# A change to a kernel

A Trainium2 kernel in raw Bass. Each change is traced through the code before it is run; then its result is given, and at the end why.

## The inputs

From the reference program:

~~~python
kernel_name = 'mk_adaln_d1_jaxref_r4_22f9aa'
~~~

The reference program's inputs, by name, type and shape:

~~~text
L0_attn_x: float32 [2, 1024, 512]
L0_attn_Wq: float32 [512, 512]
L0_attn_Wk: float32 [32, 512]
L0_attn_Wv: float32 [32, 512]
L0_attn_Wo: float32 [512, 512]
L0_attn_w_pre: float32 [512]
L0_attn_w_qn: float32 [32]
L0_attn_w_kn: float32 [32]
L0_ffn_router_weight: float32 [64, 512]
L0_ffn_e_bias: float32 [64]
L0_ffn_w_gate: float32 [64, 512, 176]
L0_ffn_w_up: float32 [64, 512, 176]
L0_ffn_w_down: float32 [64, 176, 512]
L0_ffn_sh_gate: float32 [512, 176]
L0_ffn_sh_up: float32 [512, 176]
L0_ffn_sh_down: float32 [176, 512]
L0_c: float32 [2, 512]
L0_wmod: float32 [512, 3072]
~~~

## The kernel

This version passes the check below. Parts that the changes do not touch are left out, as marked.

~~~python
import concourse.bass as bass
from concourse import mybir
from contextlib import ExitStack
B, S, D = 2, 1024, 512
H, HD = 16, 32
P = 128
NTOK = B * S
TPB = S // P
NT = NTOK // P
KC = D // P
GH = 4
NG = H // GH
E, EI, TOPK, GROUPS, TOPG = 64, 176, 8, 8, 4
CAP = 2 * 1024 * TOPK // E
HALVES = CAP // P
# ... lines 16 to 19 left out
IA = 112
IB = EI - IA
# ... lines 22 to 28 left out
CW = 256
CT = CW // P
CPB = S // CW
NCHUNK = NTOK // CW
QK = 3 * HD + 2
# ... lines 34 to 41 stand in the diff
C_COS = P
C_SIN = C_COS + TPB * HD
C_EROW = C_SIN + TPB * HD
# ... lines 45 to 47 left out
def build_program(nc, x, c_t, wmod, wq_t, wkv_t, wo_t, w_pre, w_qn, w_kn, router_t, e_bias,
# ... lines 49 to 56 left out
    ctx = ExitStack()
    with ctx:
        def sem(name):
            return ctx.enter_context(nc.semaphore(name))
        def sb(where, name, shape, dt=f32):
            return where.enter_context(nc.sbuf_tensor(name, shape, dt))
        xres = sb(ctx, "xres", [P, NT, D])
        con = sb(ctx, "con", [P, NCONST])
        mods = sb(ctx, "mods", [P, 3, B, D])
        mcol = sb(ctx, "mcol", [P, 2, KC, B])
        ident_b = sb(ctx, "ident_b", [P, P], bf16)
        bias_b = sb(ctx, "bias_b", [P, P], bf16)
        upper_b = sb(ctx, "upper_b", [P, P], bf16)
        ones_b = sb(ctx, "ones_b", [P, P], bf16)
        ones = sb(ctx, "ones", [P, HD])
        mhalf = sb(ctx, "mhalf", [P, NT + 1])
        tokid = sb(ctx, "tokid", [P, NT], i32)
        ebias = sb(ctx, "ebias", [P, E])
        wkq = sb(ctx, "wkq", [P, HD])
        rw = sb(ctx, "rw", [P, KC, E])
        wo = sb(ctx, "wo", [P, KC, D])
# ... lines 78 to 98 stand in the diff
        ct_s = sb(pre, "ct_s", [P, KC, B])
        gate_t = sb(pre, "gate_t", [B, D])
# ... lines 101 to 106 left out
        silu_c = sb(pre, "silu_c", [P, KC, B])
        st = sb(pre, "st", [P, NT, 6])
# ... lines 109 to 114 stand in the diff
        score = sb(att, "score", [P, RT, E])
        biased = sb(att, "biased", [P, RT, E])
        hi4 = sb(att, "hi4", [P, RG, 4])
        lo4 = sb(att, "lo4", [P, RG, 4])
        hi2 = sb(att, "hi2", [P, RG, 2])
# ... lines 120 to 143 left out
        v_sb = sb(att, "v_sb", [P, B, TPB, HD])
        sums_s = sb(att, "sums_s", [P, 2, CW])
        scratch = sb(att, "scratch", [P, D])
        st2 = sb(att, "st2", [P, 2, 6])
        mv2 = sb(att, "mv2", [P, 2, 2])
        ve2 = sb(att, "ve2", [P, 2])
        rstd2 = sb(att, "rstd2", [P, 2])
# ... lines 151 to 154 left out
        rr = sb(att, "rr", [P, H + 1])
# ... lines 156 to 194 left out
        ps = ctx.enter_context(nc.psum_tensor("ps", [P, 8, 512], f32))
        def pair(n):
            return ps[:, 2 * n:2 * n + 2, :]
        ga, sbias, cscale = (mods[:, n, :, :] for n in range(3))
        ident = con[:, C_ID:C_ID + P]
# ... lines 200 to 204 left out
        s_mod_in = sem("s_mod_in")
        s_rows_in = [sem(f"s_rows_in{k}") for k in range(2)]
        s_small = sem("s_small")
        s_x = [sem(f"s_x{b}") for b in range(B)]
        s_slot_init = sem("s_slot_init")
        s_init = sem("s_init")
        s_weights = sem("s_weights")
        s_h2_out = [sem(f"s_h2_out{p}") for p in range(2)]
        s_wts, s_wts_out = sem("s_wts"), sem("s_wts_out")
        s_slot = sem("s_slot")
        s_slots_in = sem("s_slots_in")
        s_sh_w = sem("s_sh_w")
        s_wu = [sem(f"s_wu{p}") for p in range(2)]
        s_wd = [sem(f"s_wd{p}") for p in range(2)]
        s_xg = [sem(f"s_xg{r}") for r in range(RING)]
        s_eg = [sem(f"s_eg{r}") for r in range(RING)]
        s_added = [sem(f"s_added{p}") for p in range(2)]
        s_acc_a = [sem(f"s_acc_a{c}") for c in range(NF)]
        s_acc_b = [sem(f"s_acc_b{c}") for c in range(NF)]
        s_out = sem("s_out")
        s_silu, s_mod, s_modv, s_ready = (sem(n) for n in ("s_silu", "s_mod", "s_modv", "s_ready"))
        s_zero = sem("s_zero")
        s_rows, s_rows_out, s_gates = sem("s_rows"), sem("s_rows_out"), sem("s_gates")
        (s_var, s_rstd, s_xn, s_xT, s_hT, s_q, s_qk, s_square, s_rope, s_ms, s_rr, s_parts, s_pack, s_packT, s_mm,
         s_max, s_nmax, s_st, s_qT) = (sem("s_" + n) for n in (
# ... lines 230 to 235 stand in the diff
         s_pay) = (sem("s_" + n) for n in (
             "oss", "oms", "orstd", "at", "atd", "var2", "rstd2", "h2", "h2t", "h2T", "lg", "ex", "sel", "pos",
             "pay"))
        s_T, s_xa, s_xd, s_gu, s_act, s_hidden, s_hh, s_hid, s_dn, s_ya, s_yd = (sem("s_e" + n) for n in (
            "T", "xa", "xd", "gu", "act", "hidden", "hh", "hid", "dn", "ya", "yd"))
        s_guh, s_gul, s_dh, s_dl, s_shh, s_shl = (sem("s_" + n) for n in (
            "guh", "gul", "dh", "dl", "shh", "shl"))
        s_fin = sem("s_fin")
        s_yfree = sem("s_yfree")
        s_step = sem("s_step")
        def hold(eng, semaphore, value):
            eng.wait_ge(semaphore, value)
            eng.sem_inc(s_step, 1)
        def accumulator(e):
            return e % 2 if e < E - SERIAL else 1
        def adds_before(e, a):
            return sum(accumulator(k) == a for k in range(e))
        def xtile(t):
            return xres[:, t, :]
# ... lines 255 to 270 stand in the diff
        def keys(q):
            return CT * (q % CPB + 1)
        def steps_before(q):
            return sum(NG * keys(k) for k in range(q))
        def steps_at(m, lag=0):
            found = []
            for q in range(NCHUNK):
                start = (CT * q + CT) * H + OFFSET + lag
                for n in range(NG * keys(q)):
                    if start + n * CT * H // (NG * keys(q)) == m:
                        found.append((q, n // keys(q), n % keys(q)))
            return found
        def step_of(q, g, kt):
# ... lines 284 to 289 stand in the diff
            return ps[:, S_BANK + n % 2, :].rearrange("p (a k) -> p a k", a=2)
        SLOTTED = 16 * RT * TOPK
        ROUTE_AT = [(RT * r + 8) * H + 6 for r in range(NR)]
        FILL_AT = [(RT * r + 9) * H + 8 for r in range(NR)]
        block = ctx.enter_context(nc.Block())
        @block.sync
        def _(sp):
# ... lines 297 to 300 left out
            def load_x(c):
                sp.dma_start(xres[:, XT * c:XT * c + XT, :], xv[:, XT * c:XT * c + XT, :])\
                  .then_inc(s_x[c * XT // TPB], 16)
            for c in range(TPB // XT):
# ... lines 305 to 315 left out
            for b in range(B):
                sp.dma_start(mods[:, :, b, :], rows_dram[b, 0:3 * D].rearrange("(n d) -> n d", d=D).unsqueeze(0)
                             .to_broadcast([P, 3, D])).then_inc(s_gates, 16)
# ... lines 319 to 324 left out
            sp.dma_start(h2_dram[NTOK:NTOK + EXTRA, :].rearrange("(t p) n -> p t n", p=P),
                         zeros[:, 0:D + E].unsqueeze(1).to_broadcast([P, EXTRA // P, D + E])).then_inc(s_init, 16)
            for p in range(2):
                sp.dma_start(acc_dram[p].rearrange("(t p) n -> p t n", p=P),
                             zeros[:, 0:D].unsqueeze(1).to_broadcast([P, (NTOK + EXTRA) // P, D])).then_inc(s_init, 16)
            for t in range(NT):
                sp.wait_ge(s_h2, t + 1)
# ... lines 332 to 349 left out
            for n in range(NSH):
                if n == RING:
                    sp.wait_ge(s_pay, NR)
                    for b in range(B):
                        sp.dma_start(gb[:, b, :], rows_dram[b, 3 * D:4 * D].unsqueeze(0).to_broadcast([P, D])).then_inc(s_gb, 16)
# ... lines 355 to 378 left out
        def _(pool):
            def inv_sqrt(dst, src, n):
                return pool.tensor_tensor(dst, src, mhalf[:, 0:n], ALU.pow)
# ... lines 382 to 387 left out
                    in_=pay[:, ii:ii + 1], in_offset=None).then_inc(s_slot, 16)
            pool.memset(h2[:, :, :], 0.0).then_inc(s_zero, 1)
# ... lines 390 to 400 stand in the diff
                inv_sqrt(rstd2[:, slot:slot + 1], ve2[:, slot:slot + 1], 1).then_inc(s_rstd2, 1)
            def causal(q, g, kt):
                n = step_of(q, g, kt)
                pool.wait_ge(s_exp, 2 * n + 2)
                at = first_query(q, kt)
                tile = probs[:, n % PROBS, :, at:at + P]
                pool.affine_select(out=tile, in_=tile, compare_op=ALU.is_ge, fill=0.0, base=0,
                                   pattern=[[0, GH], [1, P]], channel_multiplier=-1).then_inc(s_mask, 1)
            def row_rms(q):
                pool.wait_ge(s_oms, q + 1)
                inv_sqrt(orstd[:, q % 2, :], oms[:, :], CT).then_inc(s_orstd, 1)
            for t in range(FIRST, LAST + 1):
                a, odd = t - 4 - t % 2, t % 2
                for h in range(H):
# ... lines 415 to 420 stand in the diff
                        head_rms(t + 1)
                    if h == 13 and not odd and 0 <= a < NT:
                        row_rms(a // CT)
# ... lines 424 to 438 left out
            def gather(e):
                r = (e + NSH) % RING
                pool.wait_ge(s_xd, e + NSH - RING + 1)
                for h in range(HALVES):
                    at = e * HALVES + h
                    pool.indirect_dma_start(
                        out=xg[r][:, h, :], out_offset=None, in_=h2_dram,
                        in_offset=bass.IndirectOffsetOnAxis(ap=slots[:, at:at + 1], axis=0)).then_inc(s_eg[r], 16)
            def add_rows(e):
# ... lines 448 to 450 left out
                pool.sem_inc(s_yfree, 1)
# ... lines 452 to 455 left out
                for h in range(HALVES):
                    at = e * HALVES + h
                    pool.indirect_dma_start(
                        out=acc_dram[a], out_offset=bass.IndirectOffsetOnAxis(ap=slots[:, at:at + 1], axis=0),
                        in_=y[e % 2][:, h, :], in_offset=None, compute_op=ALU.add).then_inc(s_added[a], 16)
# ... lines 461 to 467 left out
        def _(act):
# ... lines 469 to 472 left out
            act.dma_start(ebias[:, :], e_bias.unsqueeze(0).to_broadcast([P, E])).then_inc(s_small, 16)
            act.dma_start(wqn_s[:, :], w_qn.unsqueeze(0).to_broadcast([P, HD])).then_inc(s_small, 16)
            act.dma_start(wkn_s[:, :], w_kn.unsqueeze(0).to_broadcast([P, HD])).then_inc(s_small, 16)
            act.dma_start(wq[:, :, :], wq_t).then_inc(s_weights, 16)
            act.dma_start(wkv[:, :, :], wkv_t).then_inc(s_weights, 16)
            act.dma_start(wo[:, :, :], wo_t).then_inc(s_weights, 16)
            act.dma_start(rw[:, :, :], router_t).then_inc(s_weights, 16)
            act.wait_ge(s_mod_in, 32)
            act.activation(silu_c[:, :, :], ct_s[:, :, :], ACT.Silu).then_inc(s_silu, 1)
# ... lines 482 to 491 stand in the diff
                b, i = divmod(t, TPB)
                if t:
                    act.wait_ge(s_rope, t)
                act.wait_ge(s_kv, t + 1)
                act.activation(qk[:, H, :], ps[:, X_BANK, 0:HD], ACT.Copy)
                act.activation(v_sb[:, b, i, :], ps[:, X_BANK, HD:2 * HD], ACT.Copy).then_inc(s_kve, 1)
            def query_out(t):
# ... lines 499 to 504 stand in the diff
                act.activation(sq[:, :, :], qk[:, :, :], ACT.Square).then_inc(s_square, 1)
            def pack_out(t):
                b, i = divmod(t, TPB)
                act.wait_ge(s_pack, t + 1)
                if t >= 2:
                    act.wait_ge(s_mm, pieces_before(t - 1))
                act.activation(qpT[:, t % 2, :, :], ps[:, Y_BANK, :].rearrange("p (g t) -> p g t", t=P), ACT.Copy)
                act.activation(kT[0:QK, b, i * P:i * P + P], ps[0:QK, X_BANK, 0:P], ACT.Copy)
            def keys_out(t):
                i = t % TPB
                if t and i == 0:
# ... lines 516 to 522 stand in the diff
                if q4 == 0 and t == CT:
                    act.wait_ge(s_rows_out, 16)
                if q4 == 0 and q >= 2:
                    act.wait_ge(s_sc, 2 * steps_before(q - 1))
                act.wait_ge(s_st, t * NG + q4 + 1)
                at = t % CT * P
                act.activation(qT[q % 2][0:QK, GH * q4:GH * q4 + GH, at:at + P],
                               ps[0:QK, X_BANK + q4 % 2, :].rearrange("p (g t) -> p g t", t=P), ACT.Copy).then_inc(s_qT, 1)
            def exponentials(q, g, kt):
                n, off = step_of(q, g, kt), first_query(q, kt)
# ... lines 533 to 551 stand in the diff
                act.wait_ge(s_h2t, t + 1)
                act.activation(h2T[:, :, :], ps[:, Z_BANK, :].rearrange("p (c t) -> p c t", t=P), ACT.Copy)\
                   .then_inc(s_h2T, 1)
            def logits_out(t):
                if t >= RT:
                    act.wait_ge(s_exr, t // RT)
# ... lines 558 to 563 stand in the diff
                    for q, g, kt in steps_at(t * H + h):
                        exponentials(q, g, kt)
                    for q, g, kt in steps_at(t * H + h, LAG):
                        if kt == keys(q) - 1:
                            copy_out(q, g)
                    if 2 <= h < 2 + NG and 0 <= t - 1 < NT:
                        stack_out(t - 1, h - 2)
                    if 0 <= t + 2 < NT:
                        if h == 8:
                            key_value_out(t + 2)
                        if h == 10:
# ... lines 575 to 580 stand in the diff
                        if h == 14:
                            pack_out(t + 1)
# ... lines 583 to 595 left out
            def rows_hi(n, p):
                hold(act, s_gu, n + 1)
                act.wait_ge(s_T, n + 3)
                act.activation(x_hi[p][:, :, :].rearrange(flat), pair(0).rearrange(flat), ACT.Copy).then_inc(s_xa, 1)
# ... lines 600 to 642 left out
            def weighted(e, p):
                hold(act, s_yfree, e + 1)
                hold(act, s_dn, e + NSH + 3)
                act.activation(y[p][:, 0, :], ps[:, 6, :], ACT.Copy,
                               scale=weight[:, ds(e * HALVES, 1)]).then_inc(s_ya, 1)
# ... lines 648 to 664 left out
        def _(pe):
            pe.wait_ge(s_silu, 1)
            for m in range(2):
                for cc in range(KC):
                    for k in range(KC):
                        col = (m * KC + cc) * B
                        last = pe.matmul(ps[:, 0, col:col + B], wmod_a[:, k, m * D + cc * P:m * D + (cc + 1) * P],
# ... lines 672 to 676 left out
            def turn_x(t):
                pe.wait_ge(s_xn, t + 1)
# ... lines 679 to 685 stand in the diff
                    pe.wait_ge(s_hT, t + 1)
                    if t >= 2:
# ... lines 688 to 701 stand in the diff
                pe.wait_ge(s_parts, t + 1)
                pe.wait_ge(s_hT, min(t + 3, NT))
                pe.wait_ge(s_kve, min(t + 2, NT))
                pe.wait_ge(s_qk, min(t + 2, NT))
# ... lines 706 to 715 stand in the diff
                for n, first, heads, lo, hi in pieces_at(i, h):
                    if n == 0:
                        pe.wait_ge(s_packT, t + 1)
# ... lines 719 to 736 stand in the diff
                for j in range(GH):
                    last = pe.transpose(ps[0:QK, X_BANK + q4 % 2, j * P:(j + 1) * P], qs[:, t % 2, GH * q4 + j, :], ident)
                last.then_inc(s_st, 1)
            def scores(q, g, kt):
                b, off, n = q // CPB, first_query(q, kt), step_of(q, g, kt)
                if g == 0 and kt == 0:
                    pe.wait_ge(s_qT, CT * (q + 1) * NG)
                for pr in range(2):
                    if 2 * n + pr >= 2:
                        pe.wait_ge(s_exp, 2 * n + pr - 1)
# ... lines 747 to 766 stand in the diff
                    pe.wait_ge(s_ex, CT * q)
                for j in range(CT):
                    for g in range(NG):
                        rows_q = oT[:, q % 2, g, j * P:(j + 1) * P]
                        last = pe.matmul(ps[:, Z_BANK, j * P:(j + 1) * P], rows_q, rows_q, start=(g == 0),
                                         stop=(g == NG - 1))
                last.then_inc(s_oss, 1)
            def out_project(t, half):
                q, j = divmod(t, CT)
# ... lines 776 to 779 left out
                for g in (2 * half, 2 * half + 1):
                    last = pe.matmul(ps[:, Z_BANK, :], oT[:, q % 2, g, j * P:(j + 1) * P], wo[:, g, :], start=(g == 0),
                                     stop=(g == NG - 1))
                if half:
                    last.then_inc(s_at, 1)
            def turn(t):
                pe.wait_ge(s_h2, t + 1)
# ... lines 787 to 796 left out
            def count(r):
# ... lines 798 to 802 left out
                for i in range(RT):
                    dst = ps[:, Z_BANK, i * E:(i + 1) * E]
                    pe.matmul(dst, ones_b[:, :], seen_b[:, :], start=True, stop=False)
                    for before in range(i):
                        pe.matmul(dst, ones_b[:, :], sel_b[:, before, :], start=False, stop=False)
# ... lines 808 to 816 left out
            for t in range(FIRST, LAST + 1):
                a, odd = t - 4 - t % 2, t % 2
                for h in range(H):
                    if 0 <= t < NT:
                        row_max(t, h)
# ... lines 822 to 828 stand in the diff
                        stack(t - 1, h - 2)
                    if 0 <= t + 2 < NT:
# ... lines 831 to 859 left out
            pe.sem_inc(s_T, 2)
            pe.sem_inc(s_gu, 2)
            pe.sem_inc(s_dn, 2)
# ... lines 863 to 871 left out
            def up(n, p, w_hi, w_lo):
                pe.wait_ge(s_hidden, n + 1)
                pe.wait_ge(s_xa, n + 1)
                both = (ps[:, 4 + p, 0:CAP], IA, 2 * IB)
# ... lines 876 to 941 left out
        def _(dve):
            dve.memset(kpad[:, :, :].bitcast(f32), 0.0)
            dve.memset(ones[:, :], 1.0)
# ... lines 945 to 948 left out
            def statistics(b):
                dve.wait_ge(s_x[b], 16 * (TPB // XT))
                for t in range(b * TPB, (b + 1) * TPB):
                    dve.bn_stats(st[:, t, :], xres[:, t, :])
                dve.drain()
                for t in range(b * TPB, (b + 1) * TPB):
# ... lines 955 to 960 stand in the diff
            dve.tensor_copy(ident_b[:, :], ident)
            dve.tensor_copy(bias_b[:, :], mask_s[:, 0:P])
            dve.tensor_copy(upper_b[:, :], mask_s[:, P:2 * P])
            dve.drain()
            dve.memset(ks[:, 3 * HD:QK], 1.0)
            dve.scalar_tensor_tensor(wkq[:, :], wqn_s[:, :], float(HD) ** -0.5, wkn_s[:, :], ALU.mult, ALU.mult)
            dve.drain()
            dve.sem_inc(s_ready, 1)
# ... lines 969 to 971 left out
            dve.tensor_scalar(mcol[:, 1, :, :], cols[:, 1, :, :], 1.0, None, ALU.add).then_inc(s_modv, 1)
            def modulation_row(n):
# ... lines 974 to 977 left out
                elif n == 2:
                    dve.tensor_scalar(dst, src, 1.0, None, ALU.add)
                else:
                    dve.drain()
                    dve.tensor_scalar(gate_t[:, :], src, 0.0, 0.5, ALU.is_ge, ALU.subtract)
                    dve.drain()
                    dve.scalar_tensor_tensor(gate_a[:, :], gate_t[:, :], 2.0, src, ALU.mult, ALU.mult)
                    dve.drain()
                    dve.tensor_scalar(gate_a[:, :], gate_a[:, :], 0.25, 2.0, ALU.max, ALU.mult)
                    dve.drain()
                    dve.tensor_tensor(dst, gate_t[:, :], gate_a[:, :], ALU.mult)
# ... lines 989 to 1001 stand in the diff
                shape = [P, H + 1, half]
                if n == 0:
                    dve.drain()
                    dve.wait_ge(s_kve, t + 1)
                    dve.wait_ge(s_qk, t + 1)
# ... lines 1007 to 1012 stand in the diff
                                      sin[:, i, half:HD].unsqueeze(1).to_broadcast(shape), ALU.mult)
                elif n == 2:
                    dve.wait_ge(s_square, t + 1)
                    dve.reduce_sum(ssq[:, :], sq[:, :, :], AX.X).then_inc(s_rope, 1)
                    dve.drain()
# ... lines 1018 to 1044 stand in the diff
                    dve.tensor_tensor(ks[:, HD:2 * HD].bitcast(f32r), t1[:, H, :], ks[:, 0:HD], ALU.subtract)\
                       .then_inc(s_parts, 1)
            def row_max(t, h):
                i = t % TPB
                for n, first, heads, lo, hi in pieces_at(i, h):
                    n += pieces_before(t)
                    dve.wait_ge(s_mm, n + 1)
                    dve.tensor_reduce(nmax[:, 1 if lo else 0, first:first + heads], max_view(n, heads, hi - lo), AX.X, ALU.max,
                                      negate=True).then_inc(s_max, 1)
            def end_max(t):
                q_parts = qs[:, t % 2, :, :]
                dve.drain()
                if t % TPB >= 4:
                    dve.tensor_tensor(nmax[:, 0, :], nmax[:, 0, :], nmax[:, 1, :], ALU.min)
                    dve.drain()
                dve.tensor_copy(q_parts[:, :, 3 * HD].bitcast(f32r), nmax[:, 0, :])
                dve.drain()
# ... lines 1062 to 1077 stand in the diff
                for j in range(CT):
                    dve.tensor_tensor_reduce(scratch[:, j * P:(j + 1) * P], ps[:, Z_BANK, j * P:(j + 1) * P], ident, 1.0, 0.0,
                                             ALU.mult, ALU.add, oms[:, j:j + 1])
                dve.drain()
                dve.tensor_scalar(oms[:, :], oms[:, :], 1.0 / D, RMS_EPS, ALU.mult, ALU.add).then_inc(s_oms, 1)
            def residual(t, n):
                q, j = divmod(t, CT)
                slot, xt = t % 2, xtile(t)
                dve.drain()
                if n == 0:
# ... lines 1088 to 1091 left out
                    dve.scalar_tensor_tensor(scratch[:, :], ps[:, Z_BANK, :], orstd[:, q % 2, j:j + 1], ga[:, t // TPB, :],
                                             ALU.mult, ALU.mult).then_inc(s_atd, 1)
                    dve.drain()
                    dve.tensor_tensor(xt, xt, scratch[:, :], ALU.add)
                else:
                    dve.bn_stats(st2[:, slot, :], xt)
                    dve.drain()
                    dve.bn_aggr(mv2[:, slot, :], st2[:, slot, :])
                    dve.drain()
                    dve.tensor_scalar(ve2[:, slot:slot + 1], mv2[:, slot, 1:2], LN_EPS, None, ALU.add).then_inc(s_var2, 1)
            def shift(t):
                slot, b = t % 2, t // TPB
                row = h2[:, slot, :]
                dve.wait_ge(s_rstd2, t + 1)
                if t == 0:
                    dve.wait_ge(s_init, 48)
# ... lines 1108 to 1118 stand in the diff
            hv = cmp_a[:, :, :, :].rearrange("p t a b -> p t (a b)")
            valid = cmp_b[:, :, :, :].rearrange("p t a b -> p t (a b)")
            key, pos = marked, score
            def route(r, n):
                v = biased[:, :, :].rearrange(grouped, m=GROUPS)
                gs = gsum[:, :, :]
                dve.drain()
                if n == 0:
                    dve.wait_ge(s_ex, RT * (r + 1))
                    dve.tensor_scalar(biased[:, :, :], ex[:, :, :], 1.0, None, ALU.add).then_inc(s_exr, 1)
                elif n == 1:
                    dve.reciprocal(score[:, :, :], biased[:, :, :])
                elif n == 2:
                    dve.tensor_tensor(biased[:, :, :], score[:, :, :], ebias[:, :].unsqueeze(1).to_broadcast(all_e), ALU.add)
# ... lines 1133 to 1186 left out
                elif n == 22:
                    dve.scalar_tensor_tensor(wts[:, :, :], wts[:, :, :], ROUTED_SCALE,
                                             wrec[:, :].unsqueeze(2).to_broadcast(all_e), ALU.mult, ALU.mult).then_inc(s_wts, 1)
# ... lines 1190 to 1205 left out
                elif n == 29:
# ... lines 1207 to 1209 left out
                    dve.scalar_tensor_tensor(miss8[:, :, :], key8[:, :, :], 0.0, trash, ALU.is_equal, ALU.mult)
                else:
                    dve.scalar_tensor_tensor(idx8[:, :, :], key8[:, :, :], -1.0, miss8[:, :, :], ALU.add, ALU.add)\
# ... lines 1213 to 1216 left out
            for cc in range(KC):
                dve.tensor_scalar(wo[:, cc, :], wo[:, cc, :], wpre[:, cc:cc + 1], None, ALU.mult)
            dve.drain()
            dve.sem_inc(s_ready, 1)
            for t in range(FIRST, LAST + 1):
                a, odd = t - 4 - t % 2, t % 2
                for h in range(H):
                    m = t * H + h
                    if h == 0 and 0 <= t - 1 < NT:
                        end_max(t - 1)
                    if 0 <= t < NT:
# ... lines 1228 to 1236 stand in the diff
                        if h < 2:
                            residual(a, h)
# ... lines 1239 to 1244 left out
                    if not odd and 0 <= a < NT and h == 12:
                        mean_square(a // CT)
                    if 0 <= t + 1 < NT:
                        if 1 <= h <= 4:
# ... lines 1249 to 1256 stand in the diff
                                route(r, n)
            for n in range(ROUTED):
                route(NR - 1, n)
            dve.drain()
            for p in range(2):
                dve.memset(hid_lo[p][IB:2 * IB, 1, :].bitcast(f32), 0.0)
            dve.drain()
            dve.sem_inc(s_hidden, 2)
            flat = "p a n -> p (a n)"
            def lo_part(dst, whole, hi):
                return dve.tensor_tensor(dst[:, :, :].rearrange(flat), whole[:, :, :].rearrange(flat),
                                         hi[:, :, :].bitcast(f32).rearrange(flat), ALU.subtract)
# ... lines 1269 to 1277 left out
            def hidden_lo(n, p):
# ... lines 1279 to 1282 left out
                dve.drain()
# ... lines 1284 to 1301 left out
            def shared_out(n, p, b):
                dve.wait_ge(s_gb, 16 * B)
                dve.wait_ge(s_dn, n + 3)
                for h, done in enumerate((s_ya, s_yd)):
                    dve.tensor_tensor(y[p][:, h, :], ps[:, 6 + h, :], b, ALU.mult).then_inc(done, 1)
                dve.drain()
# ... lines 1308 to 1310 left out
                dve.drain()
# ... lines 1312 to 1332 left out
            def weighted(e, p):
                dve.wait_ge(s_yfree, e + 1)
                dve.wait_ge(s_dn, e + NSH + 3)
                dve.tensor_scalar(y[p][:, 1, :], ps[:, 7, :], weight[:, ds(e * HALVES + 1, 1)], None,
                                  ALU.mult).then_inc(s_yd, 1)
# ... lines 1338 to 1343 left out
            def add_gated(c, arrived, acc):
# ... lines 1345 to 1347 left out
                dve.drain()
# ... lines 1349 to 1363 left out
            dve.drain()
            for c in range(NF):
                add_gated(c, s_acc_b, acc_b).then_inc(s_fin, 1)
def shape_constants(np):
# ... lines 1368 to 1384 left out
    slot = (NTOK + (np.arange(E * HALVES) % HALVES)[None, :] * P + p[:, None]).astype(np.int32)
    return con, masks, tokid, slot
def kernel(**inputs):
# ... lines 1388 to 1392 left out
    con, masks, tokid, slot = shape_constants(np)
# ... lines 1394 to 1423 left out
~~~

## The check

Each version is built for the chip and then run in the instruction-level simulator with its race detector on. The run must end, and the outputs must be finite and agree with the reference within bounds. A version can fail by a data race, a semaphore race, a deadlock, NaN or inf, wrong values, a read of memory that it has not written, or a refusal by the build. The simulator fills memory that was never written with NaN and refuses most reads of bytes that still belong to an earlier tile.

## Change 1, to the kernel above

~~~diff
--- before.py
+++ after.py
@@ -34,8 +34,9 @@
 RT = 4
 XT = 4
 NR = NT // RT
-PROBS = 3
+PROBS = 4
 LAG = 2
+LN_EXP_SET = 6
 OFFSET = 6
 FIRST, LAST = -3, NT + 4
 C_ID = 0
@@ -78,21 +79,19 @@
         mv = sb(ctx, "mv", [P, NT, 2])
         ve = sb(ctx, "ve", [P, NT])
         rstd = sb(ctx, "rstd", [P, NT])
+        center = sb(ctx, "center", [P, NT])
         att = ExitStack()
         kpad = sb(att, "kpad", [P, GH, S], f32r)
         qs = sb(att, "qs", [P, 2, H, QK])
         wq = sb(att, "wq", [P, KC, D])
         wkv = sb(att, "wkv", [P, KC, 2 * HD])
         ks = sb(att, "ks", [P, QK])
-        kh4 = sb(att, "kh4", [P, GH, HD])
-        qh = sb(att, "qh", [P, H, HD])
         qpT = sb(att, "qpT", [P, 2, NG, P], f32r)
         qk = sb(att, "qk", [P, H + 1, HD])
         t1 = sb(att, "t1", [P, H + 1, HD])
         t2 = sb(att, "t2", [P, H + 1, HD])
-        qr = sb(att, "qr", [P, H + 1, HD])
-        xn = sb(att, "xn", [P, 2, D])
-        hT = sb(att, "hT", [P, 2, KC, P])
+        xn = sb(att, "xn", [P, D])
+        hT = sb(att, "hT", [P, KC, P])
         pre = ExitStack()
         wmod_a = sb(pre, "wmod_a", [P, KC, 2 * D])
         wmod_b = sb(pre, "wmod_b", [P, KC, 4 * D])
@@ -109,6 +108,7 @@
         pre.close()
         qT = [sb(att, f"qT{p}", [P, H, CW], f32r) for p in range(2)]
         probs = sb(att, "probs", [P, PROBS, GH, CW])
+        both = sb(att, "both", [P, GH, CW])
         oT = sb(att, "oT", [P, 2, NG, CW])
         RG = RT * GROUPS
         ex = sb(att, "ex", [P, RT, E])
@@ -230,6 +230,7 @@
              "var", "rstd", "xn", "xT", "hT", "q", "qk", "square", "rope", "ms", "rr", "parts", "pack", "packT", "mm",
              "max", "nmax", "st", "qT"))
         s_sc, s_exp, s_mask, s_pv, s_on, s_div = (sem("s_" + n) for n in ("sc", "exp", "mask", "pv", "on", "div"))
+        s_both, s_bsum, s_rec, s_t2, s_hi2 = (sem("s_" + n) for n in ("both", "bsum", "rec", "t2", "hi2"))
         s_kv, s_kve, s_exr, s_posr = (sem("s_" + n) for n in ("kv", "kve", "exr", "posr"))
         s_gb = sem("s_gb")
         (s_oss, s_oms, s_orstd, s_at, s_atd, s_var2, s_rstd2, s_h2, s_h2t, s_h2T, s_lg, s_ex, s_sel, s_pos,
@@ -255,16 +256,25 @@
         def rows(b, tile):
             return tile[:, ds(b, 1), :].rearrange("p a n -> p (a n)")
         S_BANK, PV_BANK, Z_BANK, MAX_BANK, X_BANK, Y_BANK = 0, 2, 3, 4, 6, 7
+        def heads_in(width):
+            return min(GH, 512 // width)
         def pieces(i):
-            return H // 2 if i < 2 else H if i < 4 else 2 * H
+            width = (i + 1) * P
+            if width <= 512:
+                return H // heads_in(width)
+            return H + H // heads_in(width - 512)
         def pieces_before(t):
             return sum(pieces(k % TPB) for k in range(t))
         def pieces_at(i, h):
-            if i < 2:
-                return [(h // 2, h, 2, 0, (i + 1) * P)] if h % 2 == 0 else []
-            if i < 4:
-                return [(h, h, 1, 0, (i + 1) * P)]
-            return [(2 * h, h, 1, 0, 512), (2 * h + 1, h, 1, 512, (i + 1) * P)]
+            width = (i + 1) * P
+            if width <= 512:
+                k = heads_in(width)
+                return [(h // k, h, k, 0, width)] if h % k == 0 else []
+            k = heads_in(width - 512)
+            found = [(h + h // k, h, 1, 0, 512)]
+            if h % k == k - 1:
+                found.append((h + h // k + 1, h + 1 - k, k, 512, width))
+            return found
         def max_view(n, heads, width):
             bank = ps[:, MAX_BANK + n % 2, :].rearrange("p (a k) -> p a k", a=heads)
             return bank[:, :, 0:width]
@@ -284,6 +294,15 @@
             return steps_before(q) + g * keys(q) + kt
         def masks_before(q, g, kt):
             return (q * NG + g) * CT + (kt - (keys(q) - CT))
+        def pairs_added(q, g, k):
+            before = sum(NG * (keys(c) // 2 - 1) for c in range(q)) + g * (keys(q) // 2 - 1)
+            return before + min(k, keys(q) // 2 - 1)
+        def pairs_freed(n):
+            for q in range(NCHUNK):
+                for g in range(NG):
+                    for k in range(keys(q) // 2):
+                        if step_of(q, g, 2 * k) == (n - PROBS) // 2 * 2:
+                            return pairs_added(q, g, k + 1)
         def first_query(q, kt):
             return max(0, kt - (keys(q) - CT)) * P
         def unit_bank(n):
@@ -390,11 +409,20 @@
             for b in range(B):
                 tiles = slice(b * TPB, (b + 1) * TPB)
                 pool.wait_ge(s_var, b + 1)
-                inv_sqrt(rstd[:, tiles], ve[:, tiles], TPB).then_inc(s_rstd, 1)
+                inv_sqrt(rstd[:, tiles], ve[:, tiles], TPB)
+                pool.drain()
+                pool.tensor_tensor(center[:, tiles], center[:, tiles], rstd[:, tiles], ALU.mult).then_inc(s_rstd, 1)
             pool.wait_ge(s_slot_init, 16)
             def head_rms(t):
                 pool.wait_ge(s_ms, t + 1)
                 inv_sqrt(rr[:, :], ms[:, :], H + 1).then_inc(s_rr, 1)
+            def add_pair(q, g, k):
+                n = step_of(q, g, 2 * k)
+                pool.wait_ge(s_exp, 2 * n + 4)
+                if pairs_added(q, g, k):
+                    pool.wait_ge(s_bsum, pairs_added(q, g, k))
+                pool.tensor_tensor(both[:, :, :], probs[:, n % PROBS, :, :], probs[:, (n + 1) % PROBS, :, :], ALU.add)\
+                    .then_inc(s_both, 1)
             def tile_rstd(t):
                 slot = t % 2
                 pool.wait_ge(s_var2, t + 1)
@@ -415,6 +443,9 @@
                     for q, g, kt in steps_at(t * H + h):
                         if kt >= keys(q) - CT:
                             causal(q, g, kt)
+                    for q, g, kt in steps_at(t * H + h, 1):
+                        if kt % 2 and kt < keys(q) - CT:
+                            add_pair(q, g, kt // 2)
                     if h == 2 and odd and 0 <= a < NT:
                         tile_rstd(a)
                     if h == 5 and 0 <= t + 1 < NT:
@@ -482,10 +513,10 @@
             def modulate(t):
                 b = t // TPB
                 act.wait_ge(s_xT, t + 1)
-                if t >= 2:
-                    act.wait_ge(s_q, t - 1)
+                if t:
+                    act.wait_ge(s_q, t)
                 for cc in range(KC):
-                    last = act.activation(hT[:, t % 2, cc, :], ps[:, X_BANK, cc * P:(cc + 1) * P], ACT.Identity,
+                    last = act.activation(hT[:, cc, :], ps[:, X_BANK, cc * P:(cc + 1) * P], ACT.Identity,
                                           bias=mcol[:, 0, cc, b:b + 1], scale=mcol[:, 1, cc, b:b + 1])
                 last.then_inc(s_hT, 1)
             def key_value_out(t):
@@ -499,6 +530,18 @@
                 act.wait_ge(s_q, t + 1)
                 act.activation(qk[:, 0:H, :], ps[:, Y_BANK, :].rearrange("p (h d) -> p h d", d=HD), ACT.Copy)\
                    .then_inc(s_qk, 1)
+            def normalise(t):
+                if t % TPB == 0:
+                    act.wait_ge(s_rstd, t // TPB + 1)
+                if t:
+                    act.wait_ge(s_xT, t)
+                act.activation(xn[:, :], xtile(t), ACT.Identity, bias=center[:, t:t + 1], scale=rstd[:, t:t + 1])\
+                   .then_inc(s_xn, 1)
+            def second_high(t):
+                act.wait_ge(s_t2, t + 1)
+                if t >= 2:
+                    act.wait_ge(s_st, (t - 1) * NG)
+                act.activation(qs[:, t % 2, :, HD:2 * HD].bitcast(f32r), t2[:, 0:H, :], ACT.Copy).then_inc(s_hi2, 1)
             def squares(t):
                 act.wait_ge(s_kve, t + 1)
                 act.wait_ge(s_qk, t + 1)
@@ -516,7 +559,7 @@
                     act.wait_ge(s_mm, pieces_before(t))
                 for j in range(GH):
                     r = slice(HD * j, HD * j + HD)
-                    last = act.activation(kpad[r, j, i * P:i * P + P], ps[r, X_BANK, P:2 * P], ACT.Copy)
+                    last = act.activation(kpad[r, j, i * P:i * P + P], ps[0:HD, X_BANK, 0:P], ACT.Copy)
                 last.then_inc(s_packT, 1)
             def stack_out(t, q4):
                 q = t // CT
@@ -533,19 +576,23 @@
                 if n == 0:
                     act.wait_ge(s_rows_out, 16)
                 if n >= PROBS:
-                    act.wait_ge(s_pv, n - PROBS + 1)
+                    act.wait_ge(s_pv, (n - PROBS) // 2 + 1)
+                    if pairs_freed(n):
+                        act.wait_ge(s_both, pairs_freed(n))
                 for pr in range(2):
                     act.wait_ge(s_sc, 2 * n + pr + 1)
                     act.activation(probs[:, n % PROBS, 2 * pr:2 * pr + 2, off:CW], unit_bank(2 * n + pr)[:, :, off:CW],
                                    ACT.Exp).then_inc(s_exp, 1)
             def copy_out(q, g):
-                act.wait_ge(s_pv, step_of(q, g, keys(q) - 1) + 1)
+                act.wait_ge(s_pv, step_of(q, g, keys(q) - 1) // 2 + 1)
                 if q >= 2:
                     act.wait_ge(s_at, CT * (q - 1))
                 if q * NG + g >= 2:
                     act.wait_ge(s_div, q * NG + g - 1)
                 act.activation(oT[:, q % 2, g, :], ps[:, PV_BANK, 0:CW], ACT.Copy)
-                act.activation(sums_s[:, g % 2, :], ps[:, PV_BANK, CW:2 * CW], ACT.Copy).then_inc(s_on, 1)
+                total = sums_s[:, g % 2, :]
+                act.activation(total, ps[:, PV_BANK, CW:2 * CW], ACT.Ln).then_inc(s_on, 1)
+                act.activation(total, total, ACT.Exp, scale=-1.0).then_inc(s_rec, 1)
             def rows_T(t):
                 if t:
                     act.wait_ge(s_lg, t)
@@ -558,6 +605,7 @@
                 act.wait_ge(s_lg, t + 1)
                 act.activation(ex[:, t % RT, :], ps[:, Z_BANK, 0:E], ACT.Exp, scale=-1.0).then_inc(s_ex, 1)
             act.wait_ge(s_modv, 1)
+            act.add_instruction(mybir.InstLoadActFuncSet(name=nc.get_next_instruction_name(), act_func_set_id=LN_EXP_SET))
             for t in range(FIRST, LAST + 1):
                 a, odd = t - 4 - t % 2, t % 2
                 for h in range(H):
@@ -575,6 +623,10 @@
                             query_out(t + 2)
                         if h == 11:
                             squares(t + 2)
+                    if h == 7 and 0 <= t + 3 < NT:
+                        normalise(t + 3)
+                    if h == 9 and 0 <= t + 1 < NT:
+                        second_high(t + 1)
                     if h == 12 and 0 <= t + 3 < NT:
                         modulate(t + 3)
                     if 0 <= t + 1 < NT:
@@ -679,7 +731,7 @@
                 if t:
                     pe.wait_ge(s_kve, t)
                 for cc in range(KC):
-                    last = pe.transpose(ps[:, X_BANK, cc * P:(cc + 1) * P], xn[:, t % 2, cc * P:(cc + 1) * P], ident)
+                    last = pe.transpose(ps[:, X_BANK, cc * P:(cc + 1) * P], xn[:, cc * P:(cc + 1) * P], ident)
                 last.then_inc(s_xT, 1)
             def project_kv(t, cc):
                 if cc == 0:
@@ -688,14 +740,14 @@
                         pe.wait_ge(s_packT, t - 1)
                     if t >= 3:
                         pe.wait_ge(s_qT, (t - 3) * NG + 3)
-                last = pe.matmul(ps[:, X_BANK, 0:2 * HD], hT[:, t % 2, cc, :], wkv[:, cc, :], start=(cc == 0),
+                last = pe.matmul(ps[:, X_BANK, 0:2 * HD], hT[:, cc, :], wkv[:, cc, :], start=(cc == 0),
                                  stop=(cc == KC - 1))
                 if cc == KC - 1:
                     last.then_inc(s_kv, 1)
             def project_q(t, cc):
                 if cc == 0 and t >= 3:
                     pe.wait_ge(s_qT, (t - 2) * NG)
-                last = pe.matmul(ps[:, Y_BANK, :], hT[:, t % 2, cc, :], wq[:, cc, :], start=(cc == 0), stop=(cc == KC - 1))
+                last = pe.matmul(ps[:, Y_BANK, :], hT[:, cc, :], wq[:, cc, :], start=(cc == 0), stop=(cc == KC - 1))
                 if cc == KC - 1:
                     last.then_inc(s_q, 1)
             def pack(t):
@@ -706,10 +758,9 @@
                 if t >= 2:
                     pe.wait_ge(s_qT, (t - 1) * NG)
                 pe.transpose(ps[0:QK, X_BANK, 0:P], ks[:, :], ident)
-                pe.transpose(ps[:, X_BANK, P:2 * P], kh4[:, :, :].rearrange("p j d -> p (j d)"), ident)
                 for g in range(NG):
                     last = pe.transpose(ps[:, Y_BANK, g * P:(g + 1) * P],
-                                        qh[:, GH * g:GH * g + GH, :].rearrange("p j d -> p (j d)"), ident)
+                                        t2[:, GH * g:GH * g + GH, :].rearrange("p j d -> p (j d)"), ident)
                 last.then_inc(s_pack, 1)
             def row_max(t, h):
                 i = t % TPB
@@ -719,18 +770,19 @@
                     n += pieces_before(t)
                     if n >= 2:
                         pe.wait_ge(s_max, n - 1)
-                    view = max_view(n, heads, hi - lo)
+                    view, diagonal = max_view(n, heads, hi - lo), hi == (i + 1) * P
                     for a in range(heads):
-                        diagonal = hi == (i + 1) * P
                         last = pe.matmul(view[:, a, :], qpT[:, t % 2, (first + a) // GH, :],
-                                         kpad[:, (first + a) % GH, lo:hi], start=True, stop=not diagonal)
-                        if diagonal:
-                            last = pe.matmul(view[:, a, hi - lo - P:hi - lo], ident_b[:, :], bias_b[:, :], start=False,
-                                             stop=True)
+                                         kpad[:, (first + a) % GH, lo:hi], start=(a == 0),
+                                         stop=(a == heads - 1 and not diagonal))
+                    if diagonal:
+                        last = pe.matmul(view[:, :, hi - lo - P:hi - lo], ident_b[:, :],
+                                         bias_b[:, :].unsqueeze(1).to_broadcast([P, heads, P]), start=False, stop=True)
                     last.then_inc(s_mm, 1)
             def stack(t, q4):
                 if q4 == 0:
                     pe.wait_ge(s_nmax, t + 1)
+                    pe.wait_ge(s_hi2, t + 1)
                     pe.wait_ge(s_packT, min(t + 2, NT))
                 if q4 >= 2:
                     pe.wait_ge(s_qT, t * NG + q4 - 1)
@@ -747,20 +799,35 @@
                     head = GH * g + 2 * pr
                     pe.matmul(unit_bank(2 * n + pr)[:, :, off:CW], kT[0:QK, b, kt * P:kt * P + P],
                               qT[q % 2][0:QK, head:head + 2, off:CW], start=True, stop=True).then_inc(s_sc, 1)
-            def values(q, g, kt):
-                b, off, n = q // CPB, first_query(q, kt), step_of(q, g, kt)
-                if kt == 0 and q * NG + g:
+            def values(q, g, k):
+                b, n, last_pair = q // CPB, step_of(q, g, 2 * k), keys(q) // 2 - 1
+                if k == 0 and q * NG + g:
                     pe.wait_ge(s_on, q * NG + g)
-                if kt >= keys(q) - CT:
-                    pe.wait_ge(s_mask, masks_before(q, g, kt) + 1)
+                if k == last_pair:
+                    pe.wait_ge(s_mask, masks_before(q, g, 2 * k + 1) + 1)
                 else:
-                    pe.wait_ge(s_exp, 2 * n + 2)
-                for left, at in ((v_sb[:, b, kt, :], 0), (ones[:, :], CW)):
+                    pe.wait_ge(s_exp, 2 * n + 4)
+                for kt in (2 * k, 2 * k + 1):
+                    off = first_query(q, kt)
                     for j in range(GH):
-                        last = pe.matmul(ps[HD * j:HD * j + HD, PV_BANK, at + off:at + CW], left,
-                                         probs[:, n % PROBS, j, off:CW], start=(kt == 0 and at == 0),
-                                         stop=(kt == keys(q) - 1 and at == CW))
-                last.then_inc(s_pv, 1)
+                        last = pe.matmul(ps[HD * j:HD * j + HD, PV_BANK, off:CW], v_sb[:, b, kt, :],
+                                         probs[:, (n + kt % 2) % PROBS, j, off:CW], start=(kt == 0), stop=False)
+                if k:
+                    pe.wait_ge(s_both, pairs_added(q, g, k))
+                    for j in range(GH):
+                        last = pe.matmul(ps[HD * j:HD * j + HD, PV_BANK, CW:2 * CW], ones[:, :], both[:, j, :],
+                                         start=False, stop=False)
+                    last.then_inc(s_bsum, 1)
+                if k == last_pair:
+                    for kt in (2 * k, 2 * k + 1):
+                        off = first_query(q, kt)
+                        for j in range(GH):
+                            last = pe.matmul(ps[HD * j:HD * j + HD, PV_BANK, CW + off:2 * CW], ones[:, :],
+                                             probs[:, (n + kt % 2) % PROBS, j, off:CW], start=False, stop=(kt % 2 == 1))
+                if k == 0 or k == last_pair:
+                    last.then_inc(s_pv, 1)
+                else:
+                    pe.sem_inc(s_pv, 1)
             def gram(q):
                 pe.wait_ge(s_div, (q + 1) * NG)
                 if q:
@@ -822,7 +889,8 @@
                     for q, g, kt in steps_at(t * H + h):
                         scores(q, g, kt)
                     for q, g, kt in steps_at(t * H + h, LAG):
-                        values(q, g, kt)
+                        if kt % 2:
+                            values(q, g, kt // 2)
                     if t == 1:
                         modulation_row(h // KC, h % KC)
                     if 2 <= h < 2 + NG and 0 <= t - 1 < NT:
@@ -955,6 +1023,7 @@
                     dve.bn_aggr(mv[:, t, :], st[:, t, :])
                 dve.drain()
                 tiles = slice(b * TPB, (b + 1) * TPB)
+                dve.tensor_scalar(center[:, tiles], mv[:, tiles, 0], -1.0, None, ALU.mult)
                 dve.tensor_scalar(ve[:, tiles], mv[:, tiles, 1], LN_EPS, None, ALU.add).then_inc(s_var, 1)
             statistics(0)
             dve.wait_ge(s_small, 112)
@@ -989,13 +1058,6 @@
                 if n == 3:
                     dve.drain()
                     dve.sem_inc(s_rows, 1)
-            def normalise(t):
-                if t % TPB == 0:
-                    dve.wait_ge(s_rstd, t // TPB + 1)
-                if t >= 2:
-                    dve.wait_ge(s_xT, t - 1)
-                dve.tensor_scalar(xn[:, t % 2, :], xtile(t), mv[:, t, 0:1], rstd[:, t:t + 1],
-                                  ALU.subtract, ALU.mult).then_inc(s_xn, 1)
             half = HD // 2
             def rotate(t, n):
                 i = t % TPB
@@ -1007,6 +1069,9 @@
                     dve.tensor_tensor(t1[:, :, :], qk[:, :, :], cos[:, i, :].unsqueeze(1).to_broadcast([P, H + 1, HD]),
                                       ALU.mult)
                 elif n == 1:
+                    if t:
+                        dve.wait_ge(s_hi2, t)
+                        dve.wait_ge(s_pack, t)
                     dve.tensor_tensor(t2[:, :, 0:half], qk[:, :, half:HD],
                                       sin[:, i, 0:half].unsqueeze(1).to_broadcast(shape), ALU.mult)
                     dve.tensor_tensor(t2[:, :, half:HD], qk[:, :, 0:half],
@@ -1018,27 +1083,24 @@
                     dve.tensor_scalar(ms[:, :], ssq[:, :], 1.0 / HD, RMS_EPS, ALU.mult, ALU.add).then_inc(s_ms, 1)
                 else:
                     dve.drain()
-                    dve.tensor_tensor(qr[:, :, :], t1[:, :, :], t2[:, :, :], ALU.add)
+                    dve.tensor_tensor(t1[:, :, :], t1[:, :, :], t2[:, :, :], ALU.add)
             def split(t, n):
                 q_parts = qs[:, t % 2, :, :]
                 dve.drain()
                 if n == 0:
                     dve.wait_ge(s_rr, t + 1)
-                    dve.tensor_tensor(t2[:, :, :], qr[:, :, :], rr[:, :].unsqueeze(2).to_broadcast([P, H + 1, HD]),
-                                      ALU.mult)
+                    dve.tensor_tensor(t2[:, :, :], t1[:, :, :], rr[:, :].unsqueeze(2).to_broadcast([P, H + 1, HD]),
+                                      ALU.mult).then_inc(s_t2, 1)
                 elif n == 1:
                     if t >= 2:
                         dve.wait_ge(s_st, (t - 1) * NG)
                     dve.tensor_copy(q_parts[:, :, 0:HD].bitcast(f32r), t2[:, 0:H, :])
-                    dve.tensor_copy(q_parts[:, :, HD:2 * HD].bitcast(f32r), t2[:, 0:H, :])
                     dve.tensor_tensor(t1[:, H, :], t2[:, H, :], wkq[:, :], ALU.mult)
                 elif n == 2:
                     if t:
                         dve.wait_ge(s_pack, t)
-                    dve.tensor_copy(qh[:, :, :].bitcast(f32r), t2[:, 0:H, :])
                     dve.tensor_copy(ks[:, 0:HD].bitcast(f32r), t1[:, H, :])
                     dve.tensor_copy(ks[:, 2 * HD:3 * HD].bitcast(f32r), t1[:, H, :])
-                    dve.tensor_copy(kh4[:, :, :].bitcast(f32r), t1[:, H, :].unsqueeze(1).to_broadcast([P, GH, HD]))
                 else:
                     dve.tensor_tensor(q_parts[:, :, 2 * HD:3 * HD].bitcast(f32r), t2[:, 0:H, :], q_parts[:, :, 0:HD],
                                       ALU.subtract)
@@ -1062,16 +1124,9 @@
                 dve.tensor_tensor(q_parts[:, :, 3 * HD + 1].bitcast(f32r), nmax[:, 0, :], q_parts[:, :, 3 * HD],
                                   ALU.subtract).then_inc(s_nmax, 1)
                 dve.drain()
-            def divide(q, g, n):
-                total = sums_s[:, g % 2, :]
-                if n == 0:
-                    dve.wait_ge(s_on, q * NG + g + 1)
-                if n < CT:
-                    piece = total[:, n * P:(n + 1) * P]
-                    dve.reciprocal(piece, piece)
-                else:
-                    dve.drain()
-                    dve.tensor_tensor(oT[:, q % 2, g, :], oT[:, q % 2, g, :], total, ALU.mult).then_inc(s_div, 1)
+            def divide(q, g):
+                dve.wait_ge(s_rec, q * NG + g + 1)
+                dve.tensor_tensor(oT[:, q % 2, g, :], oT[:, q % 2, g, :], sums_s[:, g % 2, :], ALU.mult).then_inc(s_div, 1)
             def mean_square(q):
                 dve.wait_ge(s_oss, q + 1)
                 dve.drain()
@@ -1108,11 +1163,9 @@
                 if t >= 2:
                     dve.wait_ge(s_h2_out[slot], 16 * (t // 2))
                     dve.wait_ge(s_h2t, t - 1)
-                dve.tensor_scalar(row, xtile(t), mv2[:, slot, 0:1], rstd2[:, slot:slot + 1], ALU.subtract, ALU.mult)
+                dve.scalar_tensor_tensor(row, xtile(t), mv2[:, slot, 0:1], cscale[:, b, :], ALU.subtract, ALU.mult)
                 dve.drain()
-                dve.tensor_tensor(row, row, cscale[:, b, :], ALU.mult)
-                dve.drain()
-                dve.tensor_tensor(row, row, sbias[:, b, :], ALU.add).then_inc(s_h2, 1)
+                dve.scalar_tensor_tensor(row, row, rstd2[:, slot:slot + 1], sbias[:, b, :], ALU.mult, ALU.add).then_inc(s_h2, 1)
             all_e = [P, RT, E]
             grp = [P, RT, GROUPS, GROUPS]
             grouped = "p t (g m) -> p (t g) m"
@@ -1228,9 +1281,8 @@
                         row_max(t, h)
                     for q in range(NCHUNK):
                         for g in range(NG):
-                            n = m - ((CT * q + CT) * H + OFFSET + H // 2 * (g + 1) + LAG)
-                            if 0 <= n <= CT:
-                                divide(q, g, n)
+                            if m == (CT * q + CT) * H + OFFSET + H // 2 * (g + 1) + LAG + 1:
+                                divide(q, g)
                     if 1 <= t <= 2 and (t - 1) * H + h in (4, 8, 12, 16):
                         modulation_row(((t - 1) * H + h) // 4 - 1)
                     if odd and 0 <= a < NT:
@@ -1249,8 +1301,6 @@
                             rotate(t + 1, h - 1)
                         if 8 <= h <= 11:
                             split(t + 1, h - 8)
-                    if h == 7 and 0 <= t + 3 < NT:
-                        normalise(t + 3)
                     for r in range(NR - 1):
                         for n in range(ROUTED):
                             if m == ROUTE_AT[r] + n // 2 + (1 if n >= COUNTED else 0):
~~~

### Trace

1. Hunks in order.
- Constants: PROBS 3→4, LN_EXP_SET added.
- Buffers: `center` and `both` are new; `kh4`, `qh`, `qr` are gone; `xn` and `hT` become single.
- Semaphores: s_both, s_bsum, s_rec, s_t2, s_hi2.
- `pieces`/`pieces_at` regroup heads; `pairs_added` and `pairs_freed` are new.
- Pool: `center` product, `add_pair`.
- ACT: `modulate` on single hT, `normalise`, `second_high`, `keys_out` source, exponentials' waits, `copy_out` with Ln and Exp on `sums_s`, a table load.
- PE: single xn/hT, `pack` from t2, broadcast diagonal matmul, s_hi2 wait, paired `values`.
- DVE: `center`, rotate/split edits, one-instruction `divide`, two-instruction `shift`.

2. Row-max pieces. At i=0, width 128 gives k=4, so pieces occur at h=0,4,8,12 with n=0..3, and `pieces`=4. At i=4, width 640 gives k=4: h=3 yields 3+0=3 and then 4, while h=4 yields 5. The last h=15 yields 18 and 19, and `pieces`=16+4=20. At i=7, k=1 gives 2h and 2h+1, 32 in total. Counts match. Four heads of 128 columns fill one 2 KiB bank.

3. Do the later heads lose their sums to `start=(a == 0)`? The PSUM page of the Trainium skill says a first matmul clears the bits over the whole bank on its quadrants, and later ones without the flag overwrite where the bit is clear. Heads 1..3 occupy disjoint columns, so they overwrite; the diagonal matmul with `start=False` then adds the mask. Correct.

4. `values` for q=0: keys=2, last_pair=0. V for kt=0 starts at off 0 and kt=1 adds at off 128; the ones matmuls go to columns CW+off with clear bits, so kt=0 overwrites and kt=1 adds. For q=3: keys=8, last_pair=3. k=1,2,3 add `both` for pairs 0,1,2, and k=3 adds pair 3 directly. All eight key tiles are counted once.

5. Reuse of `both`. `add_pair(q,g,k)` waits `s_bsum` at before+k, which is reached when `values(k)` has read pair k-1. `values(k)` waits `s_both` at before+k. At the first pair of a new g, `before` equals all earlier consumptions. Does this cycle? Values k needs add k-1, which needs values k-1. By its `s_pv` wait, exponential n needs only the pair containing n-4. It descends.

6. Reuse of `probs`. Unit n=8 overwrites the slot of 4 and waits `s_pv` ≥ 3 and the Pool add of that pair. For middle k, however, `pe.sem_inc(s_pv, 1)` is not attached to a matmul. A bare increment may fire before the matmuls finish. Is the slot then unprotected? ACT also waits `s_sc` ≥ 2n+1. With 32 units in 32 positions, values for the pair (n-4, n-3) are issued at the position of n-1, before scores n; with 24 units, three units span four positions, again more than LAG=2. Matmuls complete in program order, so the scores increment covers those reads. The data side is closed by `act.wait_ge(s_sc, 2 * n + pr + 1)`. Whether the bare increment may overtake an earlier attached `s_pv` increment remains a smaller semaphore doubt.

7. Split and t2. `second_high` waits s_t2 t+1 and, for slot reuse, s_st. PE `stack` waits s_hi2. DVE overwrites t2 in rotate n=1 only after `s_hi2` ≥ t and `s_pack` ≥ t. In rotate n=3, t1 is updated in place after a drain. `pack` waits s_parts, which follows the t2 product. Removing qr loses nothing, since split n=1 replaces only t1's key row after t2 is made and drained.

8. xn and hT. `normalise(t)` waits s_xT ≥ t, meaning all turns before t are complete. `modulate(t)` waits s_q ≥ t, and project_q follows project_kv of the same tile within PE order. Bias = -mean·rstd: DVE writes -mean before the s_var increment on the following instruction; Pool drains after inv_sqrt and multiplies center. The algebra matches. `shift` gives (x-mean)·cscale, then ·rstd+sbias, also equivalent.

9. `keys_out` reads `ps[0:HD, X_BANK, 0:P]`, the transpose of ks columns 0..31, which is the same key high part kh4 held. The t2 query is unrounded at transpose, but ACT writes f32r qpT.

10. `copy_out`. ACT executes:
`act.activation(total, ps[:, PV_BANK, CW:2 * CW], ACT.Ln).then_inc(s_on, 1)`
`act.activation(total, total, ACT.Exp, scale=-1.0).then_inc(s_rec, 1)`
For q=0,g=0, the first writes sums_s[:,0,0:256] and the second reads and rewrites the same bytes. No `act.wait_ge(s_on, 1)` and no drain lies between. Does queue order close it? The VectorE page of the Trainium skill reports a same-engine read after write stale without a semaphore, including a ScalarE accumulator result used by the next op. That measured case is not this elementwise one, but it shows that FIFO issue is not completion. The surrounding code orders such pairs: `squares` waits `s_kve` and `s_qk`, both ACT's own increments, before reading qk; the new Pool product has `pool.drain()`; DVE drains between dependents. Here nothing does so, on all 32 (q,g) groups.

11. Does another wait cover it? The s_div wait is ahead of Ln and concerns two groups earlier. `divide` waits s_rec, which orders DVE after Exp, not Exp after Ln. The pair remains open.

12. Ln/Exp value: exp(-ln s)=1/s with s positive. The id 6 load cannot be checked against the printed lines; the Trainium skill names a set holding both functions without a number. `divide` fires at LAG+1, one position after copy_out, with no cycle: gram waits s_div, and copy_out's s_div wait is two groups back.

13. Weighing: the arithmetic, bank flags and pair counts hold. The unordered Ln→Exp read after write of `sums_s` on ScalarE occurs on every schedule and comes at the first group of chunk 0, before any middle-k `sem_inc`, which needs keys ≥ 6. The forecast is a data race on `sums_s`; the residual chance of passing rests on in-order elementwise execution on ACT being accepted.

Verdict before the run: it fails with a data race (chance of passing: 37 in 100).

### Result

The version failed with a data race.

~~~text
RaceCondition: Single-core race (core 0)
READ(sums_s) without proper synchronization with prior op WRITE(sums_s) which is Activation instruction #94, but this READ is only synchronized with Activation instructions through #91.
Prior Instruction I-2224 : ACT Activation out=[dt.float32@sums_s_set:[[512, 128], [1, 256]]] in=[dt.float32@ps_set+1280:[[4096, 128], [1, 256]], 0, 1, 0] func=ActivationFunctionType.Ln  update:S[s_on]++1
Current Instruction I-2225 : ACT Activation out=[dt.float32@sums_s_set:[[512, 128], [1, 256]]] in=[dt.float32@sums_s_set:[[512, 128], [1, 256]], 0, -1, 0] func=ActivationFunctionType.Exp  update:S[s_rec]++1
~~~

## Trying a fix

Step 10 found it: the prior WRITE(sums_s), Activation #94, is I-2224 (Ln), and the READ in I-2225 (Exp) is synchronized only through #91. The repair makes ACT wait for that Ln's own `s_on` increment, number q * NG + g + 1.

~~~diff
--- before.py
+++ after.py
@@ -593,4 +593,5 @@
                 total = sums_s[:, g % 2, :]
                 act.activation(total, ps[:, PV_BANK, CW:2 * CW], ACT.Ln).then_inc(s_on, 1)
+                act.wait_ge(s_on, q * NG + g + 1)
                 act.activation(total, total, ACT.Exp, scale=-1.0).then_inc(s_rec, 1)
             def rows_T(t):
~~~

The wait counts the Ln just issued, so Exp reads landed bytes in every group, and it cannot block, because nothing ahead of that increment depends on Exp. No space is added. The remaining risk is a second fault behind the first: the bare `pe.sem_inc(s_pv, 1)` in chunks with 6 or 8 keys, or the loaded table set. The score and exponential waits between pairs appear to order the bare increment, so passing is the likelier outcome. Chance of passing: 72 in 100.

The patched version passed the check.

The run confirms that the wait on Ln's completion closes the race, so the patch cures the fault; the patched version was not run on a chip. The forecast's "nothing ahead of that increment depends on Exp" holds for the same group only: the `s_div` wait ahead depends on the Exp of two groups earlier. The pass does not prove the order of the bare `s_pv` increment on a chip.

## Why change 1 failed

The rule is the checker's, shown by the message: issue order on ScalarE does not order a read after a write. Before the change, DVE ran the reciprocal on `sums_s` after its own wait on `s_on`, so no ACT instruction read the sums back.

Chip harm is unclear. The VectorE page of the Trainium skill reports a ScalarE accumulator output read stale as the next op's `scale` operand, a different case from this elementwise read; its ScalarE page says back-to-back ACTIVATEs overlap by about 93 ns.

The trace in hindsight. The forecast before the run was right. Step 10 decided it, and step 11 rightly found no covering wait.

Step 6 is false for n=8 in "and the Pool add of that pair": unit 4 is q=0, g=2, where `keys(0) // 2 - 1` is 0, so `pairs_freed(8)` is 0 and no `s_both` wait is issued.

Step 12 is false in "one position after copy_out": for keys 2, 4, 6 and 8, `divide` comes 5, 3, 3 and 2 positions later.

Step 6's doubt about the bare `pe.sem_inc(s_pv, 1)` concerns a line that stands unchanged in the patched version, and the simulator accepted it. Step 12 left set id 6 unchecked; the patched version keeps it too.

To carry over. When a change makes a ScalarE or VectorE instruction read what an earlier instruction on the same engine wrote, look between them for a drain, for a wait on a completion increment of the writer or of a later compute instruction on that queue, or for a wait on an increment that another engine made after such a wait. An increment attached to the writer does not order the reader until the reader's engine waits for it, or for an increment that another engine made after waiting for it.
